# A change to a kernel

A Trainium2 kernel in Tile. Each change is traced through the code before it is run; then its result is given, and at the end why.

## The inputs

From the reference program:

~~~python
kernel_name = 'mk_gnn_preln_d4_gnn_r8_9f9e7b'
~~~

The reference program's inputs, by name, type and shape:

~~~text
x: float32 [512, 512]
src: int32 [16384]
dst: int32 [16384]
L0_gnn_Wq: float32 [512, 512]
L0_gnn_bq: float32 [512]
L0_gnn_Wk: float32 [512, 512]
L0_gnn_bk: float32 [512]
L0_gnn_Wv: float32 [512, 512]
L0_gnn_bv: float32 [512]
L0_gnn_Wo: float32 [512, 512]
L0_gnn_bo: float32 [512]
L0_gnn_W1: float32 [512, 1024]
L0_gnn_b1: float32 [1024]
L0_gnn_W2: float32 [1024, 512]
L0_gnn_b2: float32 [512]
L0_gnn_g1: float32 [512]
L0_gnn_be1: float32 [512]
L0_gnn_g2: float32 [512]
L0_gnn_be2: float32 [512]
L1_gnn_wc: float32 [512, 512]
L1_gnn_wn: float32 [512, 512]
L1_gnn_bias: float32 [512]
L2_gnn_gate_W: float32 [512, 4]
L2_gnn_gate_b: float32 [4]
L2_gnn_Wl: float32 [4, 2, 512, 512]
L2_gnn_bl: float32 [4, 2, 512]
L2_gnn_Wr: float32 [4, 2, 512, 512]
L3_gnn_W: float32 [512, 512]
L3_gnn_b: float32 [512]
~~~

## The kernel

This version passes the check below. Parts that the changes do not touch are left out, as marked.

~~~python
from contextlib import ExitStack
import concourse.bass as bass
import concourse.tile as tile
from concourse import mybir
from concourse.masks import make_identity
from concourse._compat import with_exitstack
F32 = mybir.dt.float32
F16 = mybir.dt.float16
BF16 = mybir.dt.bfloat16
R = mybir.dt.float32r
I32 = mybir.dt.int32
AF = mybir.ActivationFunctionType
ALU = mybir.AluOpType
AX = mybir.AxisListType
PSUM = bass.MemoryType.PSUM
P = 128
N = 512
D = 512
E = 16384
NB = N // P
KB = D // P
H = 8
HD = D // H
FF = 2 * D
FB = FF // P
NX = 4
NCH = E // P
EPS = 1e-5
DIGIT = 3
M = N // 2
FAR = 2.0 ** 13
LEAST = 2.0 ** -64
# ... lines 33 to 37 left out
):
    nc = tc.nc
    const = ctx.enter_context(tc.tile_pool(name="const", bufs=1))
    wpool = ctx.enter_context(tc.tile_pool(name="wpool", bufs=5))
    bcp = ctx.enter_context(tc.tile_pool(name="bcp", bufs=6))
    small = ctx.enter_context(tc.tile_pool(name="small", bufs=4))
    rows = ctx.enter_context(tc.tile_pool(name="rows", bufs=2))
    ps_mm = tc.alloc_tile_pool(name="ps_mm", bufs=2, space=PSUM)
    ps_lo = tc.alloc_tile_pool(name="ps_lo", bufs=2, space=PSUM)
    ps_sc = tc.alloc_tile_pool(name="ps_sc", bufs=1, space=PSUM)
    banks = [(ps_mm, "mm"), (ps_mm, "mm"), (ps_lo, "lo")]
    taken = [0]
    def bank(name):
        pool, tag = banks[taken[0] % len(banks)]
        taken[0] += 1
        return pool.tile([P, 512], F32, tag=tag, name=name)
    nc.scalar.preload_act_table_set("natural_log_exp_and_others")
    sd_i = const.tile([P, 2, NCH], I32, name="sd_i")
    xs = const.tile([P, NB, D], F32, name="xs")
    nc.sync.dma_start(sd_i[:, 0, :], src.rearrange("(p c) -> p c", p=P))
    nc.scalar.dma_start(sd_i[:, 1, :], dst.rearrange("(p c) -> p c", p=P))
    nc.sync.dma_start(xs[:, 0, :], x[0:P, :])
    nc.scalar.dma_start(xs[:, 1, :], x[P:2 * P, :])
    vec_r = const.tile([40, P], F32, name="vec_r")
    BQ, BK, B1, BL, G1, BE1 = 0, 4, 8, 16, 32, 36
    def load_vecs():
        at = 0
        for v in (bq, bk, b1, *(bl[e, 0] for e in range(NX)), g1, be1):
            n = v.shape[0] // P
            nc.sync.dma_start(vec_r[at:at + n, :], v.rearrange("(r c) -> r c", c=P))
            at += n
        assert at == 40
    def load_w(ap, name, q=nc.sync):
        t = wpool.tile([P, KB, 512], F32, tag="w", name=name)
        q.dma_start(t, ap.rearrange("(k p) f -> p k f", p=P))
        return t
    def load_bc(v, name):
        t = bcp.tile([P, 512], F32, tag="bc", name=name)
        nc.sync.dma_start(t, bass.AP(tensor=v.tensor, offset=v.offset, ap=[[0, P], [1, 512]]))
        return t
    wk = load_w(Wk, "wk")
    wq = load_w(Wq, "wq", nc.scalar)
    for b in (2, 3):
        nc.sync.dma_start(xs[:, b, :], x[b * P:(b + 1) * P, :])
    load_vecs()
    wv = load_w(Wv, "wv")
    bv_b = load_bc(bv, "bv_b")
    gw = const.tile([P, KB, NX], F32, name="gw")
    nc.sync.dma_start(gw, gate_W.rearrange("(k p) e -> p k e", p=P))
    gb = const.tile([P, NX], F32, name="gb")
# ... lines 88 to 94 left out
    ones = const.tile([P, 1], F32, name="ones")
    nc.vector.memset(ones, 1.0)
    iota_h = const.tile([P, M], F16, name="iota_h")
    iota8 = const.tile([P, P, 8], F16, name="iota8")
    with tc.tile_pool(name="iotap", bufs=1) as iotap:
        iota8_i = iotap.tile([P, P, 8], I32, name="iota8_i")
        nc.gpsimd.iota(iota8_i, pattern=[[1, P], [0, 8]], base=0, channel_multiplier=0)
        nc.vector.tensor_copy(iota8, iota8_i)
        iota_i = iotap.tile([P, M], I32, name="iota_i")
        nc.gpsimd.iota(iota_i, pattern=[[1, M]], base=0, channel_multiplier=0)
        nc.gpsimd.tensor_copy(iota_h, iota_i)
    ident = const.tile([P, P], F32, name="ident")
    make_identity(nc, ident)
    minus_r = const.tile([P, P], R, name="minus_r")
    nc.vector.tensor_scalar(minus_r, ident, -1.0, None, op0=ALU.mult)
    ones_f = const.tile([P, P], F32, name="ones_f")
    nc.vector.memset(ones_f, 1.0)
    ones_r = const.tile([P, P], R, name="ones_r")
    nc.vector.tensor_copy(ones_r, ones_f)
    tri_i = const.tile([P, NX, NX], I32, name="tri_i")
    nc.gpsimd.iota(tri_i, pattern=[[1, NX], [-1, NX]], base=0, channel_multiplier=0)
    tri = const.tile([P, NX, NX], F32, name="tri")
    nc.vector.tensor_scalar(tri, tri_i, 0.0, None, op0=ALU.is_gt)
    h = const.tile([P, NB, D], F32, name="h")
    hT = const.tile([P, KB, N], F32, name="hT")
    def rsqrt_begin(ve, n, name):
        lv = small.tile([P, n], F32, tag=f"lv{n}", name=f"lv_{name}")
        nc.scalar.activation(lv, ve, AF.Ln)
        r0 = small.tile([P, n], F32, tag=f"r0{n}", name=f"r0_{name}")
        nc.scalar.activation(r0, lv, AF.Exp, scale=-0.5)
        return ve, r0, n, name
    def rsqrt_end(ve, r0, n, name):
        t = small.tile([P, n], F32, tag=f"nt{n}", name=f"nt_{name}")
        nc.vector.tensor_mul(t, r0, r0)
        nc.vector.tensor_mul(t, t, ve)
        nc.vector.tensor_scalar(t, t, -0.5, 1.5, op0=ALU.mult, op1=ALU.add)
        rs = small.tile([P, n], F32, tag=f"rs{n}", name=f"rs_{name}")
        nc.vector.tensor_mul(rs, t, r0)
        return rs
    def stats_begin(some, name):
        n = len(some)
        mv = small.tile([P, n, 2], F32, tag=f"mv{n}", name=f"mv_{name}")
        for i, row in enumerate(some):
            st = small.tile([P, 6], F32, tag="st", name=f"st_{name}_{i}")
            nc.vector.bn_stats(st, row)
            nc.vector.bn_aggr(mv[:, i, :], st)
        ve = small.tile([P, n], F32, tag=f"ve{n}", name=f"ve_{name}")
        nc.vector.tensor_scalar(ve, mv[:, :, 1], EPS, None, op0=ALU.add)
        return mv, rsqrt_begin(ve, n, name)
    def stats_end(begun):
        return begun[0], rsqrt_end(*begun[1])
    def stats(some, name):
        return stats_end(stats_begin(some, name))
    def norm_relu_begin(blocks, name):
        mv, begun = stats_begin([xs[:, b, :] for b in blocks], f"{name}{blocks[0]}")
        ts = []
        for i, b in enumerate(blocks):
            t = rows.tile([P, D], F32, tag="r0", name=f"nr_{name}{b}")
            nc.vector.tensor_scalar(t, xs[:, b, :], mv[:, i, 0:1], 0.0, op0=ALU.subtract, op1=ALU.max)
            ts.append(t)
        return ts, begun
    def norm_relu_end(blocks, name, begun, first=None):
        rs = rsqrt_end(*begun[1])
        for i, b in enumerate(blocks):
            nc.scalar.activation(h[:, b, :], begun[0][i], AF.Copy, scale=rs[:, i:i + 1])
            if first is not None:
                nc.scalar.activation(first, begun[0][i], AF.Copy, scale=rs[:, i:i + 1])
    def norm_relu(blocks, name, first=None):
        norm_relu_end(blocks, name, norm_relu_begin(blocks, name), first)
    def turn(dst_t, src_t, b, name):
        p = bank(f"tp_{name}{b}")
        for k in range(KB):
            nc.tensor.transpose(p[:, k * P:(k + 1) * P], src_t[:, b, k * P:(k + 1) * P], ident)
        nc.scalar.copy(dst_t[:, :, b * P:(b + 1) * P], p.rearrange("p (k n) -> p k n", k=KB))
    def mm(p, pairs):
        for i, (a, c) in enumerate(pairs):
            nc.tensor.matmul(p, a, c, start=(i == 0), stop=(i == len(pairs) - 1))
    def blk(t, k, j):
        return t[:, k, j * P:(j + 1) * P]
    vecs = const.tile([P, 40], F32, name="vecs")
    ffp = tc.alloc_tile_pool(name="ffp", bufs=1)
    att = tc.alloc_tile_pool(name="att", bufs=1)
    qT = att.tile([P, KB, N], F32, name="qT")
    kT = att.tile([P, KB, N], F32, name="kT")
    v = att.tile([P, NB, D], F32, name="v")
    none = att.tile([P, NB, N], F32, name="none")
    deg = const.tile([P, NB + 2], F32, name="deg")
    sq = const.tile([P, 2 * NB], F32, name="sq")
    deg_p = ctx.enter_context(tc.tile_pool(name="deg_p", bufs=1, side="right", reuse_waits="tile"))
    C = deg_p.tile([P, NB, N], R, name="C")
    ideg_b = deg_p.tile([P, N], F32, name="ideg_b")
    cnt = deg_p.tile([P, NB], F32, name="cnt")
    ct_p = tc.alloc_tile_pool(name="ct_p", bufs=1, side="right")
    CT = ct_p.tile([P, NB, N], R, name="CT")
    W = N // 2
    LEFT, RIGHT = slice(0, W), slice(W, N)
    def first_norm(blocks, begun):
        mv, rs = stats_end(begun)
        nb = small.tile([P, 2], F32, tag="nb", name=f"nb{blocks[0]}")
        nc.vector.scalar_tensor_tensor(nb, mv[:, :, 0], -1.0, rs, op0=ALU.mult, op1=ALU.mult)
        for i, b in enumerate(blocks):
            nc.scalar.activation(h[:, b, :], xs[:, b, :], AF.Relu, bias=nb[:, i:i + 1], scale=rs[:, i:i + 1])
    def project_mm(w, off, j, cols):
        p = bank(f"pqk{off}_{j}_{cols.start}")[:, :W]
        mm(p, [(blk(w, k, j), hT[:, k, cols]) for k in range(KB)])
        return p
    def project_out(p, t, off, j, cols):
        nc.scalar.activation(t[:, j, cols], p, AF.Identity, bias=vecs[:, off + j:off + j + 1])
    def project(w, t, off, j, cols):
        project_out(project_mm(w, off, j, cols), t, off, j, cols)
    AHEAD = 12
    cps = ps_lo.tile([P, M], F32, tag="lo", name="cps")
    ohp = tc.alloc_tile_pool(name="ohp", bufs=8)
    ohd = {}
    by_act = {}
    def row_act(c):
        if c < NCH and c % 16 in (5, 10, 15):
            dist = ohp.tile([P, M], F16, tag="dist", bufs=2, name=f"dist{c}")
            nc.scalar.activation(dist, iota_h, AF.Abs, bias=nsrc[:, c:c + 1])
            by_act[c] = ohp.tile([P, M], BF16, tag="oha", bufs=5, name=f"oha{c}")
            nc.scalar.activation(by_act[c], dist, AF.Relu, bias=dw_f[:, c:c + 1], scale=ndw[:, c:c + 1])
    def count(c):
        if c % 8 == 0:
            ohd[0] = ohp.tile([P, P, 8], F16, tag="ohd", bufs=3, name=f"ohd{c}")
            nc.vector.tensor_tensor(ohd[0], iota8, dlow_h[:, None, c:c + 8].to_broadcast([P, P, 8]), op=ALU.is_equal)
        if c in by_act:
            ohs = by_act.pop(c)
        else:
            ohs = ohp.tile([P, M], BF16, tag="ohs", name=f"ohs{c}")
            nc.vector.tensor_scalar(ohs, iota_h, src_f[:, c:c + 1], dw_f[:, c:c + 1],
                                    op0=ALU.is_equal, op1=ALU.mult)
        nc.tensor.matmul(cps, ohd[0][:, :, c % 8], ohs, start=(c == 0), stop=(c == NCH - 1))
    def turn_vecs():
        pv = bank("pv")
        nc.tensor.transpose(pv[:, :40], vec_r, ident[:40, :40])
        nc.scalar.copy(vecs, pv[:, :40])
    def place(i):
        hf, b = divmod(i, NB)
        return hf, b, slice(hf * W, (hf + 1) * W)
    psc, sm, far, rz, aps = {}, {}, {}, {}, {}
    def scores(i):
        hf, b, cols = place(i)
        psc[i] = ps_sc.tile([P, H, W], F32, tag="sc", name=f"psc{i}")
        for j in range(KB):
            for g in range(2):
                o = g * HD
                nc.tensor.matmul(psc[i][:, 4 * g + j, :], kT[o:o + HD, j, b * P:(b + 1) * P], qT[o:o + HD, j, cols],
                                 start=(j % 2 == 0), stop=True, skip_group_check=True)
    def maximum(i):
        hf, b, cols = place(i)
        if i == 0:
            m = rows.tile([P, D], F32, tag="r1", name="m0")[:, :W]
        else:
            m = soft.tile([P, W], F32, tag="m", name=f"m{i}")
        nc.vector.tensor_reduce(m, psc[i].rearrange("p h n -> p n h"), axis=AX.X, op=ALU.max)
        sm[i] = (soft.tile([P, H, W], F32, tag="s", bufs=3, name=f"s{i}"), m)
    def maximum_far(i):
        hf, b, cols = place(i)
        far[i] = soft.tile([P, W], R, tag="mr", name=f"mr{i}")
        nc.vector.tensor_add(far[i], sm[i][1], none[:, b, cols])
    def minus_max(i):
        for g in range(H // 2):
            nc.tensor.matmul(psc[i][:, 2 * g:2 * g + 2, :], minus_r, far[i][:, None, :].to_broadcast([P, 2, W]),
                             start=False, stop=True, skip_group_check=True)
    def exponent(i):
        s, m = sm[i]
        for g in (slice(0, 4), slice(4, 8)):
            nc.scalar.activation(s[:, g, :], psc[i][:, g, :], AF.Exp, scale=1.0 / 8.0)
    def squares(i):
        _, m = sm[i]
        nc.scalar.activation(m, m, AF.Square, accum_out=sq[:, i:i + 1])
    def total(i):
        s, _ = sm[i]
        za = soft.tile([P, 4, W], F32, tag="za", bufs=2, name=f"za{i}")
        nc.vector.tensor_add(za, s[:, 0:4, :], s[:, 4:8, :])
        nc.vector.tensor_add(za[:, 0:2, :], za[:, 0:2, :], za[:, 2:4, :])
        z = za[:, 2, :]
        nc.vector.scalar_tensor_tensor(z, za[:, 0, :], H * LEAST, za[:, 1, :], op0=ALU.max, op1=ALU.add)
        r = soft.tile([P, 1, W], F32, tag="r", name=f"r{i}")
        nc.scalar.activation(r[:, 0, :], z, AF.Ln)
        nc.scalar.activation(r[:, 0, :], r[:, 0, :], AF.Exp, scale=-1.0)
        rz[i] = (z, r)
    def weight(i):
        z, r = rz[i]
        nc.vector.scalar_tensor_tensor(z, z, -1.0, r[:, 0, :], op0=ALU.mult, op1=ALU.mult)
        nc.vector.scalar_tensor_tensor(r[:, 0, :], z, 2.0, r[:, 0, :], op0=ALU.add, op1=ALU.mult)
        rz[i] = r
    def spread(i):
        s, _ = sm[i]
        nc.vector.scalar_tensor_tensor(s, s, LEAST, rz[i].to_broadcast([P, H, W]), op0=ALU.max, op1=ALU.mult)
    def gather(i):
        hf, b, cols = place(i)
        s, _ = sm[i]
        if b == 0:
            aps[hf] = [ps_lo.tile([P, 2, W], F32, tag="lo", name=f"aps{hf}_{k}") for k in range(2)]
        for j in range(KB):
            for g in range(2):
                o = g * HD
                nc.tensor.matmul(aps[hf][j // 2][o:o + HD, j % 2, :], v[:, b, (2 * j + g) * HD:(2 * j + g + 1) * HD],
                                 s[:, 4 * g + j, :], start=(b == 0 and j % 2 == 0), stop=(b == NB - 1),
                                 skip_group_check=True)
    def v_mm(b, p=None, ks=range(KB)):
        p = bank(f"pv{b}") if p is None else p
        for k in ks:
            nc.tensor.matmul(p, blk(hT, k, b), wv[:, k, :], start=(k == 0), stop=(k == KB - 1))
        return p
    def v_add(b, p):
        nc.vector.tensor_add(v[:, b, :], p, bv_b)
    def add_bo(b):
        nc.vector.tensor_add(h[:, b, :], h[:, b, :], bo_b)
    def heads_out(hf):
        for k in range(2):
            nc.scalar.copy(qT[:, 2 * k:2 * k + 2, hf * W:(hf + 1) * W], aps[hf][k])
    def wo_mm(b, p, ks):
        for k in ks:
            nc.tensor.matmul(p, blk(qT, k, b), wo[:, k, :], start=(k == 0), stop=(k == KB - 1))
    def residual(p, b, name):
        y = rows.tile([P, D], F32, tag="r0", name=f"{name}{b}")
        nc.vector.tensor_add(y, p, h[:, b, :])
        return y
    def count_turn(b):
        p = bank(f"pc{b}")
        for j in range(NB):
            nc.tensor.transpose(p[:, j * P:(j + 1) * P], blk(CT, j, b).bitcast(F32), ident)
        return lambda: nc.scalar.activation(C[:, b, :], p, AF.Copy, accum_out=cnt[:, b:b + 1])
    def norm1(b, y, mv, rs, i=0):
        nc.vector.tensor_scalar(h[:, b, :], y, mv[:, i, 0:1], rs[:, i:i + 1], op0=ALU.subtract, op1=ALU.mult)
    def turn1(hf):
        ps = [bank(f"tp_h1_{hf}_{i}").rearrange("p (k n) -> p k n", k=2) for i in range(2)]
        for i in range(2):
            for k in range(KB):
                nc.tensor.transpose(ps[k // 2][:, k % 2, i * P:(i + 1) * P], h[:, 2 * hf + i, k * P:(k + 1) * P], ident)
        for k in range(KB):
            nc.scalar.activation(hT[:, k, hf * W:(hf + 1) * W], ps[k // 2][:, k % 2, :], AF.Identity,
                                 bias=vecs[:, BE1 + k:BE1 + k + 1], scale=vecs[:, G1 + k:G1 + k + 1])
    def affine1(b):
        nc.vector.tensor_mul(h[:, b, :], h[:, b, :], g1_b)
        nc.vector.tensor_add(h[:, b, :], h[:, b, :], be1_b)
    ffT = {}
    def ff_up_mm(hf, f):
        if f == 0:
            ffT[hf] = ffp.tile([P, FB, W], F32, tag="ffT", name=f"ffT{hf}")
        p = bank(f"pff{hf}_{f}").rearrange("p (i n) -> p i n", i=2)
        for i in range(2):
            mm(p[:, i, :], [(blk(w1[f // 4], k, (f + i) % 4), hT[:, k, hf * W:(hf + 1) * W]) for k in range(KB)])
        return p
    def ff_up_out(hf, f, p):
        for i in range(2):
            nc.scalar.activation(ffT[hf][:, f + i, :], p[:, i, :], AF.Relu,
                                 bias=vecs[:, B1 + f + i:B1 + f + i + 1])
    def ff_up(hf, f):
        ff_up_out(hf, f, ff_up_mm(hf, f))
    def ff_down(b, p, fs):
        c = (b % 2) * P
        for f in fs:
            nc.tensor.matmul(p, ffT[b // 2][:, f, c:c + P], w2[f // 4][:, f % 4, :], start=(f == 0), stop=(f == FB - 1))
    def norm2_a(b, y):
        mv, begun = stats_begin([y], f"l2_{b}")
        t = rows.tile([P, D], F32, tag="r1", name=f"t2_{b}")
        nc.vector.scalar_tensor_tensor(t, y, mv[:, 0, 0:1], g2_b, op0=ALU.subtract, op1=ALU.mult)
        return t, begun
    def norm2_b(b, t, begun):
        rs = rsqrt_end(*begun)
        nc.vector.scalar_tensor_tensor(xs[:, b, :], t, rs, xs[:, b, :], op0=ALU.mult, op1=ALU.add)
        return norm_relu_begin((b,), "n1_")
    def norm2_c(b, begun):
        norm_relu_end((b,), "n1_", begun)
    def add_be2(b):
        nc.vector.tensor_add(xs[:, b, :], xs[:, b, :], be2_b)
    top = const.tile([P, 1], F32, name="top")
    def digits(b):
        di = soft.tile([P, 2, M], I32, tag="di", bufs=4, name=f"di{b}")
        for g in range(2):
            at = DIGIT * (2 * b + g)
            if 2 * b + g < 2 * NB - 1:
                nc.vector.tensor_scalar(di[:, g, :], vi, at, (1 << DIGIT) - 1,
                                        op0=ALU.logical_shift_right, op1=ALU.bitwise_and)
            else:
                nc.vector.tensor_scalar(di[:, g, :], vi, at, None, op0=ALU.logical_shift_right)
                nc.vector.tensor_reduce(top, di[:, g, :], axis=AX.X, op=ALU.max)
                nc.vector.tensor_scalar(deg[:, NB:NB + 1], top, float(1 << DIGIT), float(4 * E),
                                        op0=ALU.is_ge, op1=ALU.mult)
        di = di.rearrange("p g n -> p (g n)")
        nc.vector.tensor_scalar(none[:, b, :], di, 0.0, FAR, op0=ALU.is_equal, op1=ALU.mult)
        return lambda: nc.scalar.activation(CT[:, b, :], di, AF.Copy, accum_out=deg[:, b:b + 1])
    def score_check():
        most = const.tile([P, 1], F32, name="most")
        nc.vector.tensor_reduce(most, sq, axis=AX.X, op=ALU.max)
        nc.vector.tensor_scalar(deg[:, NB + 1:NB + 2], most, 2.0 ** 34, float(4 * E), op0=ALU.is_ge, op1=ALU.mult)
    def check_mm():
        pall = bank("pall")
        nc.tensor.matmul(pall[:1, :NB + 2], ones, deg, start=True, stop=True)
        return pall
    def check_out(pall):
        total = const.tile([1, 1], F32, name="total")
        nc.vector.tensor_reduce(total, pall[:1, :NB + 2], axis=AX.X, op=ALU.add)
        nc.vector.tensor_scalar(flag, total, float(E), None, op0=ALU.not_equal)
    ET = mybir.EngineType
    with tc.manual_schedule(engines={ET.PE, ET.DVE, ET.Activation}):
        pk = {}
        first = [(wk, kT, BK, j, LEFT) if i == 0 else (wq, qT, BQ, j, LEFT) for j in range(KB) for i in range(2)]
        first += [(wk, kT, BK, j, RIGHT) for j in range(2)]
        slow_i = const.tile([P, NCH], I32, name="slow_i")
        nc.vector.tensor_scalar(slow_i, sd_i[:, 0, :], M - 1, None, op0=ALU.bitwise_and)
        src_f = const.tile([P, NCH], F32, name="src_f")
        nc.vector.tensor_copy(src_f, slow_i)
        dlow_i = const.tile([P, NCH], I32, name="dlow_i")
        nc.vector.tensor_scalar(dlow_i, sd_i[:, 1, :], P - 1, None, op0=ALU.bitwise_and)
        dlow_h = const.tile([P, NCH], F16, name="dlow_h")
        nc.vector.tensor_copy(dlow_h, dlow_i)
        shi = const.tile([P, NCH], I32, name="shi")
        nc.vector.tensor_scalar(shi, sd_i[:, 0, :], 8, None, op0=ALU.logical_shift_right)
        dw_i = const.tile([P, NCH], I32, name="dw_i")
# ... lines 408 to 412 left out
        nsrc = const.tile([P, NCH], F32, name="nsrc")
        nc.vector.tensor_scalar(nsrc, src_f, -1.0, None, op0=ALU.mult)
        ndw = const.tile([P, NCH], F32, name="ndw")
        nc.vector.tensor_scalar(ndw, dw_f, -1.0, None, op0=ALU.mult)
        for c in range(NCH):
            if c == 3:
                begun = stats_begin([xs[:, b, :] for b in (0, 1)], "n0_0")
                for i in range(c, AHEAD + c):
                    row_act(i)
            if c == 6:
                first_norm((0, 1), begun)
            if c in (11, 13):
                turn(hT, h, (c - 11) // 2, "h0_")
            if c == 16:
                begun = stats_begin([xs[:, b, :] for b in (2, 3)], "n0_2")
            if c == 19:
                turn_vecs()
            if c == 20:
                first_norm((2, 3), begun)
            if c in (27, 30):
                turn(hT, h, 2 + (c - 27) // 3, "h0_")
            i, at = divmod(c - 17, 9)
            if 0 <= i < len(first):
                w, t, off, j, cols = first[i]
                if at == 0:
                    pk[i] = project_mm(w, off, j, cols)
                elif at == 5:
                    project_out(pk[i], t, off, j, cols)
            if c == NCH - 8:
                scores(0)
            if c >= 3:
                row_act(c + AHEAD)
            count(c)
        ohp.release()
        soft = tc.alloc_tile_pool(name="soft", bufs=2, reuse_waits="tile")
        vi = soft.tile([P, M], I32, tag="vi", bufs=1, name="vi")
        banks[:] = [(ps_mm, "mm")]
        maximum(0)
        pk = [project_mm(wk, BK, j, RIGHT) for j in (3, 2)]
# ... lines 452 to 456 left out
        project_out(pk[0], kT, BK, 3, RIGHT)
# ... lines 458 to 460 left out
        project_out(pk[1], kT, BK, 2, RIGHT)
# ... lines 462 to 479 left out
        p = project_mm(wq, BQ, 2, RIGHT)
        project_out(p, qT, BQ, 2, RIGHT)
# ... lines 482 to 484 left out
        p = project_mm(wq, BQ, 3, RIGHT)
# ... lines 486 to 489 left out
        project_out(p, qT, BQ, 3, RIGHT)
        exponent(2)
        weight(1)
        spread(1)
        p = project_mm(wq, BQ, 0, RIGHT)
        project_out(p, qT, BQ, 0, RIGHT)
        scores(3)
        total(2)
        p = project_mm(wq, BQ, 1, RIGHT)
        project_out(p, qT, BQ, 1, RIGHT)
        gather(1)
        maximum(3)
# ... lines 502 to 535 left out
        ys = [residual(pw[0], 0, "y")]
        st = [stats_begin(ys[:1], "l1_0")]
        wo_mm(1, pw[1], range(KB))
        spread(4)
        rs = [stats_end(st[0])]
        ys.append(residual(pw[1], 1, "y"))
        st.append(stats_begin(ys[1:], "l1_1"))
        scores(6)
        gather(4)
# ... lines 545 to 572 left out
        ps_x = tc.alloc_tile_pool(name="ps_x", bufs=4, space=PSUM, reuse_waits="tile")
# ... lines 574 to 604 left out
        y = residual(pw[0], 2, "y")
        st = stats_begin([y], "l1_2")
        n1 = norm2_b(0, *a2)
        norm1(2, y, *stats_end(st))
        y = residual(pw[1], 3, "y")
        st = stats_begin([y], "l1_3")
        norm2_c(0, n1)
        norm1(3, y, *stats_end(st))
# ... lines 613 to 632 left out
        ideg = const.tile([P, NB], F32, name="ideg")
        icnt = const.tile([P, NB], F32, name="icnt")
        nanf = const.tile([P, NB], F32, name="nanf")
        nc.vector.tensor_scalar(ideg, deg[:, :NB], 1.0, None, op0=ALU.max)
        nc.vector.reciprocal(ideg, ideg)
        isd1 = const.tile([P, NB], F32, name="isd1")
        nc.vector.tensor_scalar(isd1, deg[:, :NB], 1.0, None, op0=ALU.add)
        rs4 = rsqrt_end(*rsqrt_begin(isd1, NB, "isd"))
        isd = const.tile([P, NB], F32, name="isd")
# ... lines 642 to 648 left out
        banks[:] = [(ps_mm, "mm")]
        turn(hT, h, 0, "h2_")
        turn(hT, h, 1, "h2_")
        banks[:] = [(ps_x, "x")]
        p2, p3 = bank("pf22"), bank("pf23")
# ... lines 654 to 664 left out
    ps = tc.alloc_tile_pool(name="ps", bufs=8, space=PSUM, reuse_waits="tile")
    banks[:] = [(ps, "ps")]
    ffp.release()
    def split_hi(hi, lo, full):
        nc.scalar.copy(hi, full)
        return lambda: nc.vector.tensor_sub(lo, full, hi.bitcast(F32))
    def split(hi, lo, full):
        split_hi(hi, lo, full)()
    main = ctx.enter_context(tc.tile_pool(name="main", bufs=1, reuse_waits="tile"))
    two = ctx.enter_context(tc.tile_pool(name="two", bufs=2, reuse_waits="tile"))
    ws = ctx.enter_context(tc.tile_pool(name="ws", bufs=4, reuse_waits="tile"))
    uu = ctx.enter_context(tc.tile_pool(name="uu", bufs=6, reuse_waits="tile"))
    def quarter(t, a, b):
        return t[:, 2 * a:2 * a + 2, W * b:W * (b + 1)]
    def left_steps(t, s, keep=None):
        a11, a12, a21, a22 = (quarter(t, j, i) for i in range(2) for j in range(2))
        last = a21 if keep is None else keep
        return (a11, a12, s[:, 2], a22, s[:, 0], s[:, 1], last), [
            lambda: nc.vector.tensor_add(s[:, 0], a21, a22),
            lambda: nc.vector.tensor_sub(s[:, 1], s[:, 0], a11),
            lambda: nc.vector.tensor_sub(last, a11, a21),
            lambda: nc.vector.tensor_sub(s[:, 2], a12, s[:, 1])]
    def right_steps(t, s, keep=None):
        b11, b12, b21, b22 = (quarter(t, i, j) for i in range(2) for j in range(2))
        last = b12 if keep is None else keep
        return (b11, b21, b22, s[:, 2], s[:, 0], s[:, 1], last), [
            lambda: nc.vector.tensor_sub(s[:, 0], b12, b11),
            lambda: nc.vector.tensor_sub(s[:, 1], b22, s[:, 0]),
            lambda: nc.vector.tensor_sub(last, b22, b12),
            lambda: nc.vector.tensor_sub(s[:, 2], b21, s[:, 1])]
    def all_of(factors, steps):
        for step in steps:
            step()
        return factors
    def left_sums(*a):
        return all_of(*left_steps(*a))
    def right_sums(*a):
        return all_of(*right_steps(*a))
    def halves(name):
        return bank(name).rearrange("p (m n) -> p m n", m=2)
    def product(p, i, some, fresh=False):
        for m in range(2):
            for l, r in some:
                for k in range(2):
                    nc.tensor.matmul(p[:, m, :], l[i][:, k, m * P:(m + 1) * P], r[i][:, k, :], start=fresh,
                                     stop=(k == 1), skip_group_check=True)
                    fresh = False
    def plus(x, p, y=None):
        t = uu.tile([P, 2, W], F32, tag="u", name="u_sum") if y is None else y
        nc.vector.tensor_add(t, p, x)
        return t
    def seven(name, terms, first, result):
        pa, pb, pc = (halves(f"{name}_{i}") for i in "abc")
        for t in range(len(terms)):
            for p, i in ((pa, 0), (pb, 5), (pc, 4)):
                product(p, i, terms[t:t + 1], t == 0)
        left, right = first(pa)
        u2 = plus(right, pb, None)
        product(pb, 6, terms)
# ... lines 724 to 731 left out
    def sums_tile(name):
        return ws.tile([P, 3, 2, W], F32, tag="ws", name=f"ws_{name}")
    def weights0(e):
        l = []
        for nm, src_w in (("wr0", Wr), ("wl0", Wl)):
            w = load_w(src_w[e, 0], f"{nm}_{e}")
            l.append(left_sums(w, sums_tile(f"{nm}_{e}")))
        return l
    wcs, wns = load_w(wc, "wcs"), load_w(wn, "wns")
    bias1_b = load_bc(bias1, "bias1_b")
    pair = main.tile([P, 2, NB, D], F32, tag="pair", name="pair")
    beta = pair.bitcast(R)
    hs = main.tile([P, 2, NB, D], R, tag="hs", name="hs")
    def beta_quarter(i, j, value):
        return split_hi(*(beta[:, g, 2 * i:2 * i + 2, j * W:(j + 1) * W] for g in range(2)), value)
    def add_bias1(b):
        nc.vector.tensor_add(xs[:, b, :], xs[:, b, :], bias1_b)
    def alpha_mm(b):
        p = bank(f"pal{b}")
        mm(p, [(blk(hT, k, b), wcs[:, k, :]) for k in range(KB)])
        return lambda: nc.vector.tensor_add(xs[:, b, :], p, xs[:, b, :])
    def gamma_mm(b, p=None, some=range(NB)):
        p = bank(f"psu{b}") if p is None else p
        for j in some:
            for i in range(2):
                nc.tensor.matmul(p, blk(CT, j, b), beta[:, i, j, :], start=(j == 0 and i == 0),
                                 stop=(j == NB - 1 and i == 1))
        return lambda: nc.vector.scalar_tensor_tensor(xs[:, b, :], p, icnt[:, b:b + 1], xs[:, b, :],
                                                      op0=ALU.mult, op1=ALU.add)
    def gamma_begin(b):
        return norm_relu_begin((b,), "n2_")
    def gamma_end(b, begun):
        norm_relu_end((b,), "n2_", begun, hs[:, 0, b, :])
    def hs_low(b):
        nc.vector.tensor_sub(hs[:, 1, b, :], h[:, b, :], hs[:, 0, b, :].bitcast(F32))
    def turn_pe(b):
        p = bank(f"tp_h3_{b}")
        for k in range(KB):
            nc.tensor.transpose(p[:, k * P:(k + 1) * P], h[:, b, k * P:(k + 1) * P], ident)
        return lambda: nc.scalar.copy(hT[:, :, b * P:(b + 1) * P], p.rearrange("p (k n) -> p k n", k=KB))
    def gates_mm(b):
        mm(pg[:, b * NX:(b + 1) * NX], [(blk(hT, k, b), gw[:, k, :]) for k in range(KB)])
    def around_mm(b):
        for k in range(KB):
            for i in range(2):
                nc.tensor.matmul(pag[k], blk(hs[:, i, :, :], b, k), C[:, b, :], start=(b == 0 and i == 0),
                                 stop=(b == NB - 1 and i == 1))
    with tc.manual_schedule(engines={ET.PE, ET.DVE, ET.Activation}):
        RB, rb = right_steps(wns, sums_tile("wns"))
        ub, last = (uu.tile([P, 2, W], F32, tag="u", name=n) for n in ("u_first", "u_last"))
        L, ls = left_steps(hT, sums_tile("hT"), last)
        B = [(L, RB)]
# ... lines 784 to 876 left out
        spair = main.tile([P, 2, NB, D], F32, tag="pair", name="sums")
        sums = spair.rearrange("p g s (k n) -> p g s k n", k=2)
        agT = main.tile([P, KB, N], F32, tag="agT", name="agT")
        XR = [right_sums(hT, sums[:, 0, 0:3], sums[:, 0, 3])]
# ... lines 881 to 885 left out
    te_p = ctx.enter_context(tc.tile_pool(name="te_p", bufs=1, side="right", reuse_waits="tile"))
    def copied(p):
        t = uu.tile([P, 2, W], F32, tag="u", name="u_first")
        nc.scalar.copy(t, p)
        return t, t
    eTs = {}
    def weights1(e):
        wl = load_w(Wl[e, 1], f"wl1_{e}")
        wr = load_w(Wr[e, 1], f"wr1_{e}")
        b = load_bc(bl[e, 1], f"bl_b{e}")
        l = right_sums(wl, sums_tile(f"wl1_{e}"))
        r = right_sums(wr, sums_tile(f"wr1_{e}")) if e < NX - 1 else wr
        return l, r, b
    def hidden(e, ws0):
        eT = two.tile([P, KB, N], F32, tag="eT", name=f"eT{e}")
        def result(i, j, value):
            v = value(None)
            for m in range(2):
                o = BL + e * KB + 2 * i + m
                nc.scalar.activation(eT[:, 2 * i + m, j * W:(j + 1) * W], v[:, m, :], AF.Relu, bias=vecs[:, o:o + 1])
        seven(f"pe{e}", [(ws0[0], XR[0]), (ws0[1], XR[1])], copied, result)
        eTs[e] = eT
    def gates():
        lg = main.tile([P, NB, NX], F32, name="lg")
        nc.vector.tensor_add(lg, pg[:, :NB * NX].rearrange("p (b e) -> p b e", e=NX),
                             gb[:, None, :].to_broadcast([P, NB, NX]))
        rank = main.tile([P, NB, NX], F32, name="rank")
        for b in range(NB):
            lj = lg[:, b, None, :].to_broadcast([P, NX, NX])
            li = lg[:, b, :, None].to_broadcast([P, NX, NX])
            ra = small.tile([P, NX, NX], F32, tag="ra", name=f"ra{b}")
            rb = small.tile([P, NX, NX], F32, tag="rb", name=f"rb{b}")
# ... lines 918 to 922 left out
        gt = main.tile([P, NB, NX], F32, name="gt")
        g4 = main.tile([P, NB], F32, name="g4")
# ... lines 925 to 927 left out
        z4 = main.tile([P, NB], F32, name="z4")
# ... lines 929 to 933 left out
    def close(e, b, t, zz, gt):
        q = bank(f"pq{e}_{b}")
        mm(q, [(blk(C, a, b), zz[:, i, a, :]) for a in range(NB) for i in range(2)])
        nc.vector.scalar_tensor_tensor(t, q, ideg[:, b:b + 1], t, op0=ALU.mult, op1=ALU.add)
        r = rows.tile([P, D], F32, tag="r1", name=f"re{e}_{b}")
        nc.scalar.activation(r, t, AF.Relu, scale=gt[:, b, e:e + 1])
        nc.vector.tensor_add(xs[:, b, :], xs[:, b, :], r)
    scratch = h.rearrange("p s (k n) -> p s k n", k=2)
    def outer(e, w, gt):
        wl, wr, bl_b = w
        eT = eTs[e]
        L = left_sums(eT, scratch[:, 0:3], scratch[:, 3])
        zz = main.tile([P, 2, NB, D], R, tag="hs", name=f"zz{e}")
        def result_z(i, j, value):
            v = value(None)
            hi, lo = (zz[:, g, 2 * i:2 * i + 2, j * W:(j + 1) * W] for g in range(2))
            split(hi, lo, v)
        seven(f"pz{e}", [(L, wl)], copied, result_z)
        te = te_p.tile([P, NB, D], F32, tag="te", name=f"te{e}")
        if e < NX - 1:
            bias = [bl_b[:, None, j * W:(j + 1) * W].to_broadcast([P, 2, W]) for j in range(2)]
            def first_o(p):
                ts = []
                for j in range(2):
                    t = uu.tile([P, 2, W], F32, tag="u", name=f"u_b{e}_{j}")
                    nc.vector.tensor_add(t, p, bias[j])
                    ts.append(t)
                return ts
            def result_o(i, j, value):
                t = te[:, 2 * i:2 * i + 2, j * W:(j + 1) * W]
                if (i, j) == (0, 0):
                    nc.vector.tensor_add(t, value(None), bias[0])
                else:
                    value(t)
# ... lines 968 to 980 left out
    def weighted(b, w3, b3_b, gs):
        p = bank(f"ph{b}")
        mm(p, [(blk(hT, k, b), w3[:, k, :]) for k in range(KB)])
        t = rows.tile([P, D], F32, tag="r0", name=f"th{b}")
        nc.vector.tensor_add(t, p, b3_b)
        gg = rows.tile([P, D], F32, tag="r1", name=f"gg{b}")
        nc.scalar.activation(gs[:, 0, b, :], t, AF.Copy, scale=isd[:, b:b + 1])
        nc.scalar.activation(gg, t, AF.Copy, scale=isd[:, b:b + 1])
        nc.vector.tensor_sub(gs[:, 1, b, :], gg, gs[:, 0, b, :].bitcast(F32))
    def sums_of(p, b, some, gs):
        for c in some:
            for i in range(2):
                nc.tensor.matmul(p, blk(C, c, b), gs[:, i, c, :], start=(c == 0 and i == 0),
                                 stop=(c == NB - 1 and i == 1))
    def out_of(p, b, parts):
        r = rows.tile([P, D], F32, tag="r1", name=f"rm{b}")
        o = uu.tile([P, 2, W], F32, tag="u", name=f"o{b}").rearrange("p m n -> p (m n)")
        n = D // parts
        for i in range(parts):
            c = slice(i * n, (i + 1) * n)
            nc.scalar.activation(r[:, c], p[:, c], AF.Relu, scale=isd[:, b:b + 1])
            nc.vector.tensor_add(o[:, c], r[:, c], xs[:, b, c])
            q = (nc.sync, nc.scalar)[i]
            q.dma_start(out[b * P:(b + 1) * P, c], o[:, c])
    with tc.manual_schedule(engines={ET.PE}):
# ... lines 1006 to 1022 left out
        gs = main.tile([P, 2, NB, D], R, tag="hs", name="gs")
# ... lines 1024 to 1047 left out
):
    nc = tc.nc
    const = ctx.enter_context(tc.tile_pool(name="const", bufs=1))
    wpool = ctx.enter_context(tc.tile_pool(name="wpool", bufs=5))
    bcp = ctx.enter_context(tc.tile_pool(name="bcp", bufs=6))
    ohp = ctx.enter_context(tc.tile_pool(name="ohp", bufs=8))
    small = ctx.enter_context(tc.tile_pool(name="small", bufs=4))
    rows = ctx.enter_context(tc.tile_pool(name="rows", bufs=3))
    ps_acc = ctx.enter_context(tc.tile_pool(name="ps_acc", bufs=4, space=PSUM))
    ps = ctx.enter_context(tc.tile_pool(name="ps", bufs=4, space=PSUM))
    def bank(name):
        return ps.tile([P, 512], F32, tag="ps", name=name)
    sd_i = const.tile([P, 2, NCH], I32, name="sd_i")
    nc.sync.dma_start(sd_i[:, 0, :], src.rearrange("(p c) -> p c", p=P))
    nc.sync.dma_start(sd_i[:, 1, :], dst.rearrange("(p c) -> p c", p=P))
    xs = const.tile([P, NB, D], F32, name="xs")
    for b in range(NB):
        nc.sync.dma_start(xs[:, b, :], x[b * P:(b + 1) * P, :])
    vec_r = const.tile([32, P], F32, name="vec_r")
    at = 0
# ... lines 1068 to 1072 left out
    BQ, BK, B1, BL = 0, 4, 8, 16
    def load_w(ap, name):
        t = wpool.tile([P, KB, 512], F32, tag="w", name=name)
        nc.sync.dma_start(t, ap.rearrange("(k p) f -> p k f", p=P))
        return t
    def load_bc(v, name):
        t = bcp.tile([P, 512], F32, tag="bc", name=name)
        nc.sync.dma_start(t, bass.AP(tensor=v.tensor, offset=v.offset, ap=[[0, P], [1, 512]]))
        return t
    wq = load_w(Wq, "wq")
    wk = load_w(Wk, "wk")
    wv = load_w(Wv, "wv")
    bv_b = load_bc(bv, "bv_b")
    gw = const.tile([P, KB, NX], F32, name="gw")
    nc.sync.dma_start(gw, gate_W.rearrange("(k p) e -> p k e", p=P))
    gb = const.tile([P, NX], F32, name="gb")
# ... lines 1089 to 1091 left out
    ident = const.tile([P, P], F32, name="ident")
    make_identity(nc, ident)
    ones = const.tile([P, 1], F32, name="ones")
    nc.vector.memset(ones, 1.0)
    iota_i = const.tile([P, N], I32, name="iota_i")
    nc.gpsimd.iota(iota_i, pattern=[[1, N]], base=0, channel_multiplier=0)
    iota_h = const.tile([P, N], F16, name="iota_h")
    nc.vector.tensor_copy(iota_h, iota_i)
    tri_i = const.tile([P, NX, NX], I32, name="tri_i")
    nc.gpsimd.iota(tri_i, pattern=[[1, NX], [-1, NX]], base=0, channel_multiplier=0)
    tri = const.tile([P, NX, NX], F32, name="tri")
    nc.vector.tensor_scalar(tri, tri_i, 0.0, None, op0=ALU.is_gt)
    sd_f = const.tile([P, 2, NCH], F32, name="sd_f")
    nc.vector.tensor_copy(sd_f, sd_i)
    h = const.tile([P, NB, D], F32, name="h")
    hT = const.tile([P, KB, N], F32, name="hT")
    def stats(row, name):
        st = small.tile([P, 6], F32, tag="st", name=f"st_{name}")
        nc.vector.bn_stats(st, row)
        mv = small.tile([P, 2], F32, tag="mv", name=f"mv_{name}")
        nc.vector.bn_aggr(mv, st)
        ve = small.tile([P, 1], F32, tag="ve", name=f"ve_{name}")
        nc.vector.tensor_scalar(ve, mv[:, 1:2], EPS, None, op0=ALU.add)
        sq = small.tile([P, 1], F32, tag="sq", name=f"sq_{name}")
        nc.scalar.activation(sq, ve, AF.Sqrt)
        rs = small.tile([P, 1], F32, tag="rs", name=f"rs_{name}")
        nc.vector.reciprocal(rs, sq)
        return mv, rs
    def norm_relu(b, name):
        mv, rs = stats(xs[:, b, :], f"{name}{b}")
        t = rows.tile([P, D], F32, tag="r0", name=f"nr_{name}{b}")
        nc.vector.tensor_scalar(t, xs[:, b, :], mv[:, 0:1], 0.0, op0=ALU.subtract, op1=ALU.max)
        nc.scalar.activation(h[:, b, :], t, AF.Copy, scale=rs)
    def turn(dst_t, src_t, b, name):
        p = bank(f"tp_{name}{b}")
        for k in range(KB):
            nc.tensor.transpose(p[:, k * P:(k + 1) * P], src_t[:, b, k * P:(k + 1) * P], ident)
        nc.scalar.copy(dst_t[:, :, b * P:(b + 1) * P], p.rearrange("p (k n) -> p k n", k=KB))
    def mm(p, pairs):
        for i, (a, c) in enumerate(pairs):
            nc.tensor.matmul(p, a, c, start=(i == 0), stop=(i == len(pairs) - 1))
    def blk(t, k, j):
        return t[:, k, j * P:(j + 1) * P]
    vecs = const.tile([P, 32], F32, name="vecs")
# ... lines 1136 to 1138 left out
    cps = [ps_acc.tile([P, 512], F32, tag="acc", name=f"cps{j}") for j in range(NB)]
    for c in range(NCH):
        ohs = ohp.tile([P, N], F16, tag="ohs", name=f"ohs{c}")
        nc.vector.tensor_scalar(ohs, iota_h, sd_f[:, 0, c:c + 1], None, op0=ALU.is_equal)
        ohd = ohp.tile([P, N], F16, tag="ohd", name=f"ohd{c}")
# ... lines 1144 to 1149 left out
    CT = const.tile([P, NB, N], F32, name="CT")
    mask = const.tile([P, NB, N], F16, name="mask")
    deg = const.tile([P, NB], F32, name="deg")
# ... lines 1153 to 1155 left out
    def layer0():
        with tc.tile_pool(name="att", bufs=1) as att, tc.tile_pool(name="att2", bufs=2) as att2:
            qT = att.tile([P, KB, N], F32, name="qT")
            kT = att.tile([P, KB, N], F32, name="kT")
            v = att.tile([P, NB, D], F32, name="v")
            aoT = att.tile([P, KB, N], F32, name="aoT")
# ... lines 1162 to 1170 left out
            aps = [ps_acc.tile([P, 512], F32, tag="acc", name=f"aps{j}") for j in range(KB)]
            def av(b, s):
                for hh in range(H):
                    o = (hh % 2) * HD
                    nc.tensor.matmul(aps[hh // 2][o:o + HD, :], v[:, b, hh * HD:(hh + 1) * HD], s[:, hh, :],
                                     start=(b == 0), stop=(b == NB - 1), skip_group_check=True)
            before = None
            for b in range(NB):
                s = att2.tile([P, H, N], F32, name=f"s{b}", tag="s")
# ... lines 1180 to 1185 left out
                m = att.tile([P, 4, N], F32, name=f"m{b}", tag="tree")
# ... lines 1187 to 1191 left out
                z = att.tile([P, 4, N], F32, name=f"z{b}", tag="tree")
# ... lines 1193 to 1206 left out
            for b in range(NB):
                p = bank(f"pwo{b}")
                mm(p, [(blk(aoT, k, b), wo[:, k, :]) for k in range(KB)])
                y = rows.tile([P, D], F32, tag="r0", name=f"y{b}")
                nc.vector.tensor_add(y, p, h[:, b, :])
                mv, rs = stats(y, f"l1_{b}")
                t = rows.tile([P, D], F32, tag="r1", name=f"t{b}")
# ... lines 1214 to 1216 left out
    def adjacency(ahT, ah):
        for j in range(NB):
            nc.gpsimd.tensor_scalar(ahT[:, j, :], CT[:, j, :], ideg[:, j:j + 1], None, op0=ALU.mult)
        for b in range(NB):
            p = bank(f"pah{b}")
            for j in range(NB):
                nc.tensor.transpose(p[:, j * P:(j + 1) * P], ahT[:, j, b * P:(b + 1) * P], ident)
            nc.scalar.copy(ah[:, b, :], p)
    layer0()
    main = ctx.enter_context(tc.tile_pool(name="main", bufs=1))
    two = ctx.enter_context(tc.tile_pool(name="two", bufs=2))
    ideg = const.tile([P, NB], F32, name="ideg")
    nc.vector.tensor_scalar(ideg, deg, 1.0, None, op0=ALU.max)
    nc.vector.reciprocal(ideg, ideg)
    isd = const.tile([P, NB], F32, name="isd")
# ... lines 1232 to 1237 left out
    cnt = const.tile([P, NB], F32, name="cnt")
    nc.vector.tensor_copy(cnt, pcnt[:, :NB])
    icnt = const.tile([P, NB], F32, name="icnt")
    nc.vector.tensor_scalar(icnt, cnt, 1.0, None, op0=ALU.max)
    nc.vector.reciprocal(icnt, icnt)
    nanf = const.tile([P, NB], F32, name="nanf")
    nc.vector.reciprocal(nanf, cnt)
    nc.vector.tensor_scalar(nanf, nanf, 0.0, None, op0=ALU.mult)
    ahT = main.tile([P, NB, N], F32, tag="beta", name="ahT")
    ah = main.tile([P, NB, N], F32, name="ah")
# ... lines 1248 to 1253 left out
    ffT = main.tile([P, FB, N], F32, name="ffT")
# ... lines 1255 to 1263 left out
    for b in range(NB):
        p = bank(f"pf2{b}")
        mm(p, [(blk(ffT, f, b), w2[f // 4][:, f % 4, :]) for f in range(FB)])
        y = rows.tile([P, D], F32, tag="r0", name=f"y2{b}")
        nc.vector.tensor_add(y, p, h[:, b, :])
        mv, rs = stats(y, f"l2_{b}")
        t = rows.tile([P, D], F32, tag="r1", name=f"t2{b}")
# ... lines 1271 to 1277 left out
    beta = main.tile([P, NB, D], F32, tag="beta", name="beta")
# ... lines 1279 to 1296 left out
    lg = main.tile([P, NB, NX], F32, name="lg")
    nc.vector.tensor_add(lg, pg[:, :NB * NX].rearrange("p (b e) -> p b e", e=NX),
                         gb[:, None, :].to_broadcast([P, NB, NX]))
    rank = main.tile([P, NB, NX], F32, name="rank")
    for b in range(NB):
        lj = lg[:, b, None, :].to_broadcast([P, NX, NX])
        li = lg[:, b, :, None].to_broadcast([P, NX, NX])
        ra = small.tile([P, NX, NX], F32, tag="ra", name=f"ra{b}")
        rb = small.tile([P, NX, NX], F32, tag="rb", name=f"rb{b}")
# ... lines 1306 to 1310 left out
    gt = main.tile([P, NB, NX], F32, name="gt")
    g4 = main.tile([P, NB], F32, name="g4")
# ... lines 1313 to 1315 left out
    z4 = main.tile([P, NB], F32, name="z4")
# ... lines 1317 to 1320 left out
    agT = main.tile([P, KB, N], F32, tag="agT", name="agT")
# ... lines 1322 to 1326 left out
    for e in range(NX):
# ... lines 1328 to 1335 left out
        eT = two.tile([P, KB, N], F32, tag="eT", name=f"eT{e}")
# ... lines 1337 to 1342 left out
        zz = two.tile([P, NB, D], F32, tag="zz", name=f"zz{e}")
# ... lines 1344 to 1347 left out
        for b in range(NB):
# ... lines 1349 to 1351 left out
            t = rows.tile([P, D], F32, tag="r0", name=f"te{e}_{b}")
            nc.vector.tensor_add(t, p, bl_b)
            r = rows.tile([P, D], F32, tag="r1", name=f"re{e}_{b}")
# ... lines 1355 to 1360 left out
    gg = main.tile([P, NB, D], F32, tag="agT", name="gg")
    for b in range(NB):
        p = bank(f"ph{b}")
        mm(p, [(blk(hT, k, b), w3[:, k, :]) for k in range(KB)])
        t = rows.tile([P, D], F32, tag="r0", name=f"th{b}")
        nc.vector.tensor_add(t, p, b3_b)
        nc.scalar.activation(gg[:, b, :], t, AF.Copy, scale=isd[:, b:b + 1])
    for b in range(NB):
        p = bank(f"pm{b}")
        mm(p, [(blk(ah, a, b), gg[:, a, :]) for a in range(NB)])
        t = rows.tile([P, D], F32, tag="r0", name=f"tm{b}")
        nc.vector.scalar_tensor_tensor(t, p, deg[:, b:b + 1], gg[:, b, :], op0=ALU.mult, op1=ALU.add)
        r = rows.tile([P, D], F32, tag="r1", name=f"rm{b}")
        nc.scalar.activation(r, t, AF.Relu, scale=isd[:, b:b + 1])
        o = rows.tile([P, D], F32, tag="r2", name=f"o{b}")
# ... lines 1376 to 1378 left out
def kernel_body(ctx, tc, *args):
    nc = tc.nc
    keep = ctx.enter_context(tc.tile_pool(name="keep", bufs=1))
    flag = keep.tile([1, 1], I32, name="flag")
    fast(tc, flag, *args)
    with tc.If(nc.values_load(flag[:1, :1], min_val=0, max_val=1) > 0):
        general(tc, *args)
_INS = ['x', 'src', 'dst', 'L0_gnn_Wq', 'L0_gnn_bq', 'L0_gnn_Wk', 'L0_gnn_bk', 'L0_gnn_Wv', 'L0_gnn_bv',
# ... lines 1387 to 1389 left out
_OUTS = [((512, 512), 'float32')]
def kernel(**inputs):
# ... lines 1392 to 1398 left out
    for name in _INS:
        a = _np.ascontiguousarray(inputs[name])
        arrays[f"in_{name}_dram"] = a
        args.append(nc.dram_tensor(f"in_{name}_dram", a.shape, _mybir.dt.from_np(a.dtype), kind="ExternalInput").ap())
    for i, (shape, dtype) in enumerate(_OUTS):
        dt = _mybir.dt.from_np(_np.dtype(dtype))
        args.append(nc.dram_tensor(f"out_{i}_dram", shape, dt, kind="ExternalOutput").ap())
# ... lines 1406 to 1411 left out
~~~

## The check

Each version is built for the chip and then run in the instruction-level simulator with its race detector on. The run must end, and the outputs must be finite and agree with the reference within bounds. A version can fail by a data race, a semaphore race, a deadlock, NaN or inf, wrong values, a read of memory that it has not written, or a refusal by the build. The simulator fills memory that was never written with NaN and refuses most reads of bytes that still belong to an earlier tile. Tile gives a tile its slot at its first write; tiles of one tag take their slots in the order in which the code first writes them, while other ready work may be reordered; a deadlock over slots is found when the kernel is built.

## Change 1, to the kernel above

~~~diff
--- before.py
+++ after.py
@@ -208,15 +208,17 @@
     ohd = {}
     by_act = {}
     def row_act(c):
-        if c < NCH and c % 16 in (5, 10, 15):
+        if 5 < c < NCH and c % 16 in (5, 10, 15):
             dist = ohp.tile([P, M], F16, tag="dist", bufs=2, name=f"dist{c}")
             nc.scalar.activation(dist, iota_h, AF.Abs, bias=nsrc[:, c:c + 1])
             by_act[c] = ohp.tile([P, M], BF16, tag="oha", bufs=5, name=f"oha{c}")
             nc.scalar.activation(by_act[c], dist, AF.Relu, bias=dw_f[:, c:c + 1], scale=ndw[:, c:c + 1])
+    def targets(c):
+        ohd[0] = ohp.tile([P, P, 8], F16, tag="ohd", bufs=3, name=f"ohd{c}")
+        nc.vector.tensor_tensor(ohd[0], iota8, dlow_h[:, None, c:c + 8].to_broadcast([P, P, 8]), op=ALU.is_equal)
     def count(c):
-        if c % 8 == 0:
-            ohd[0] = ohp.tile([P, P, 8], F16, tag="ohd", bufs=3, name=f"ohd{c}")
-            nc.vector.tensor_tensor(ohd[0], iota8, dlow_h[:, None, c:c + 8].to_broadcast([P, P, 8]), op=ALU.is_equal)
+        if c % 8 == 0 and c > 0:
+            targets(c)
         if c in by_act:
             ohs = by_act.pop(c)
         else:
@@ -393,7 +395,7 @@
     with tc.manual_schedule(engines={ET.PE, ET.DVE, ET.Activation}):
         pk = {}
         first = [(wk, kT, BK, j, LEFT) if i == 0 else (wq, qT, BQ, j, LEFT) for j in range(KB) for i in range(2)]
-        first += [(wk, kT, BK, j, RIGHT) for j in range(2)]
+        first += [(wk, kT, BK, j, RIGHT) for j in range(KB)]
         slow_i = const.tile([P, NCH], I32, name="slow_i")
         nc.vector.tensor_scalar(slow_i, sd_i[:, 0, :], M - 1, None, op0=ALU.bitwise_and)
         src_f = const.tile([P, NCH], F32, name="src_f")
@@ -414,15 +416,14 @@
         nc.vector.tensor_scalar(nsrc, src_f, -1.0, None, op0=ALU.mult)
         ndw = const.tile([P, NCH], F32, name="ndw")
         nc.vector.tensor_scalar(ndw, dw_f, -1.0, None, op0=ALU.mult)
+        begun = stats_begin([xs[:, b, :] for b in (0, 1)], "n0_0")
+        targets(0)
+        first_norm((0, 1), begun)
+        for i in range(AHEAD):
+            row_act(i)
         for c in range(NCH):
-            if c == 3:
-                begun = stats_begin([xs[:, b, :] for b in (0, 1)], "n0_0")
-                for i in range(c, AHEAD + c):
-                    row_act(i)
-            if c == 6:
-                first_norm((0, 1), begun)
-            if c in (11, 13):
-                turn(hT, h, (c - 11) // 2, "h0_")
+            if c in (3, 5):
+                turn(hT, h, (c - 3) // 2, "h0_")
             if c == 16:
                 begun = stats_begin([xs[:, b, :] for b in (2, 3)], "n0_2")
             if c == 19:
@@ -431,34 +432,32 @@
                 first_norm((2, 3), begun)
             if c in (27, 30):
                 turn(hT, h, 2 + (c - 27) // 3, "h0_")
-            i, at = divmod(c - 17, 9)
+            i, at = divmod(c - 8, 10)
             if 0 <= i < len(first):
                 w, t, off, j, cols = first[i]
                 if at == 0:
                     pk[i] = project_mm(w, off, j, cols)
                 elif at == 5:
                     project_out(pk[i], t, off, j, cols)
-            if c == NCH - 8:
+            if c == NCH - 24:
                 scores(0)
-            if c >= 3:
-                row_act(c + AHEAD)
+            row_act(c + AHEAD)
             count(c)
         ohp.release()
         soft = tc.alloc_tile_pool(name="soft", bufs=2, reuse_waits="tile")
         vi = soft.tile([P, M], I32, tag="vi", bufs=1, name="vi")
         banks[:] = [(ps_mm, "mm")]
         maximum(0)
-        pk = [project_mm(wk, BK, j, RIGHT) for j in (3, 2)]
+        p = project_mm(wq, BQ, 2, RIGHT)
         nc.vector.tensor_copy(vi, cps)
         d = [digits(0)]
         maximum_far(0)
         minus_max(0)
         squares(0)
-        project_out(pk[0], kT, BK, 3, RIGHT)
+        project_out(p, qT, BQ, 2, RIGHT)
         d.append(digits(1))
         d[0]()
         exponent(0)
-        project_out(pk[1], kT, BK, 2, RIGHT)
         d += [digits(2), digits(3)]
         pv = [v_mm(0)]
         scores(1)
@@ -477,17 +476,15 @@
         exponent(1)
         spread(0)
         v_add(1, pv[1])
-        p = project_mm(wq, BQ, 2, RIGHT)
-        project_out(p, qT, BQ, 2, RIGHT)
+        p = project_mm(wq, BQ, 3, RIGHT)
+        project_out(p, qT, BQ, 3, RIGHT)
         scores(2)
         gather(0)
         total(1)
-        p = project_mm(wq, BQ, 3, RIGHT)
         maximum(2)
         maximum_far(2)
         minus_max(2)
         squares(2)
-        project_out(p, qT, BQ, 3, RIGHT)
         exponent(2)
         weight(1)
         spread(1)
~~~

### Trace

1. The diff, in order.
   - `row_act`: the guard becomes `5 < c < NCH`, so chunk 5 drops out of the Activation route (tags `dist`, `oha`).
   - `targets(c)`: new function holding the `ohd` build (tag `ohd`, 3 slots). `count` calls it only for `c > 0`.
   - `first`: the RIGHT part for `wk` grows from 2 to 4 entries, so the list goes from 10 to 12.
   - Before the loop: `stats_begin`, `targets(0)`, `first_norm((0, 1), begun)` and `row_act` for 0..11 now stand ahead of chunk 0.
   - `turn` for blocks 0 and 1 moves from c = 11, 13 to c = 3, 5 (banks, `hT`).
   - The projections go from `divmod(c - 17, 9)` to `divmod(c - 8, 10)` (banks, `kT`, `qT`, `vecs`).
   - `scores(0)` moves from c = 120 to c = 104 (tag `sc`). `row_act(c + AHEAD)` loses its guard.
   - After the loop: the two `wk` RIGHT projections go, and `wq` RIGHT j = 2 and 3 each move earlier.

2. One-hot route. Does each chunk still get exactly one `ohs`? The preamble covers `row_act` 0..11, where only 10 qualifies. The loop then calls 12 at c = 0, 13 at c = 1, 15 at c = 3, up to 127 at c = 115; later calls fail `c < NCH`. Chunk 5 is absent from `by_act`, so `count(5)` takes the Vector branch. Each other qualifying chunk is made once and popped once. With a lead of 12, at most three `oha` tiles are pending against 5 slots, and each `dist` is consumed by the next instruction. This route closes.

3. `ohd`. `targets(0)` sets `ohd[0]` before `count(0)` reads `ohd[0][:, :, 0]`. `count(8)` calls `targets(8)`, and `count(120)` calls `targets(120)`. There are three slots, with one tile live at a time on the PE side. `dlow_h` and `iota8` are written above the call, so the operands are present.

4. First norm ahead of the loop. `xs` blocks 0 and 1 come from DMAs issued at the top. `first_norm` ends the statistics that `stats_begin` opened, so `begun` holds the right pair; it is reassigned at c = 16 and consumed at c = 20. `h[:, 0]` and `h[:, 1]` are therefore written before `turn` at c = 3 and 5. The rsqrt tags have 4 slots and two users here, so nothing blocks.

5. `hT` for the projections. Entry 0 at c = 8 reads `hT[:, k, 0:256]`, which is blocks 0 and 1, written at c = 3 and 5. The first RIGHT entry is i = 8, at c = 88; blocks 2 and 3 are turned at c = 27 and 30. The reads of `hT` come after its writes.

6. Trips of the projection schedule.
   - i = 0: matmul at c = 8, output at c = 13.
   - i = 1: c = 18 and 23.
   - i = 7: c = 78 and 83.
   - i = 11: c = 118 and 123, within the loop's last chunk 127.
   - `scores(0)` at c = 104 needs `kT` and `qT` LEFT, complete at c = 83. `scores(2)` and `scores(3)` need `kT` RIGHT, complete at c = 123.

   The destination data is in time.

7. The other operand of `project_out` is its bias:
   `nc.scalar.activation(t[:, j, cols], p, AF.Identity, bias=vecs[:, off + j:off + j + 1])`.
   Who writes `vecs`, and when? The tile is created by `vecs = const.tile([P, 40], F32, name="vecs")`. The one printed writer is in `turn_vecs`: `nc.scalar.copy(vecs, pv[:, :40])`. It is called under `if c == 19:`, which the diff carries as an unchanged context line.
   - Before: i = 0 starts at c = 17 and its output is at 17 + 5 = 22, after 19.
   - After: the output of i = 0 is at 8 + 5 = 13, six chunks before 19.

   So the first bias read, `vecs[:, 4:5]` (BK + 0), precedes the only write.

8. Can anything reorder this? The block is `tc.manual_schedule(engines={ET.PE, ET.DVE, ET.Activation})`, and both the read and the write are Activation instructions, so they stand in the written order. The Trainium skill (the PSUM page) says the ScalarE queue is strict FIFO. Dependency tracking sees no earlier writer of `vecs` at c = 13 and hence has nothing to wait for; the later copy can only become a write after that read. The DMA into `vec_r` fills a different tile and does not supply `vecs`. Lines 408 to 412 are unseen; they stand between `dw_i` and `nsrc`, where `dw_f` has to be made, and nothing printed points to a `vecs` write there.

9. Extent of the early read. Only i = 0 is hit, since i = 1 reads at c = 23. The affected output is `kT[:, 0, 0:256]`. The column has been given no data, and under the stated check never-written memory is NaN. If that were carried on, it would go into scores 0 and 1 and so into the softmax. The illegal read itself comes first, at c = 13.

10. PSUM during the loop. `banks` rotates mm, mm, lo, and `cps` holds one of the two lo slots.
    - c = 3 takes mm, c = 5 mm, c = 8 lo, drained by the read at c = 13.
    - c = 18 and 19 (`pv`) take mm, mm; c = 27 takes lo.
    - c = 28 and 30 take mm, mm.

    Each previous holder has its drain written before the reuse, so no cycle arises. `ps_sc` has one slot of [P, 8, 256] F32, 8 KiB or four banks, and `scores(0)` is its first user; 2 + 2 + 4 = 8 banks.

11. After the loop. `p = project_mm(wq, BQ, 2, RIGHT)` takes one mm slot and is drained by `project_out(p, qT, BQ, 2, RIGHT)` before `v_mm(0)`. j = 3 is drained at once, and j = 0, 1 follow unchanged. All four `qT` RIGHT blocks remain covered for the second half, and `kT` RIGHT j = 2, 3 now come from the loop. Lines 458 to 460 and 462 to 479 are partly left out and are not relied on.

12. Weighing. Steps 2 to 6, 10 and 11 show no fault. Step 7 is certain on every schedule because both instructions share one in-order queue: the bias column is read before its sole write. The forecast is a read of never-written memory at the first projection's output. NaN further on would be the same fault seen later, and a refusal while building is a lesser possibility because `vecs` has no slot yet at that read.

Verdict before the run: it reads memory that it has not written, or goes out of bounds (chance of passing: 4 in 100).

### Result

The version read memory that it had not written, or went out of bounds.

~~~text
RuntimeError: Attempt to read data for sbuf tensor vecs_167 (id: 40) accessed memory that's uninitialized
~~~

## Trying a fix

Step 7 found it: `vecs_167 (id: 40)` is the bias tile `vecs`, uninitialized at the c = 13 read because `turn_vecs` stands at c = 19. The repair must write it before 13. c = 11 does so and keeps the changed projection schedule.

~~~diff
--- before.py
+++ after.py
@@ -427,5 +427,5 @@
             if c == 16:
                 begun = stats_begin([xs[:, b, :] for b in (2, 3)], "n0_2")
-            if c == 19:
+            if c == 11:
                 turn_vecs()
             if c == 20:
~~~

At c = 11 the copy into `vecs` precedes the first bias read on the same engine. The bank order stays mm, mm, lo, mm, mm: `pv` is still the fourth or fifth request and its slot's former holder, the turn of c = 3, is drained. The transpose waits for the `vec_r` loads, which depend on nothing in the loop. The remaining risk is a second fault hidden behind this read, in the earlier `scores(0)` or the left-out lines. Chance of passing: 88 in 100.

The patched version passed the check.

The run confirms the write at c = 11 ahead of the c = 13 read; the patched version was not run on a chip. The patch cures the fault and gives up nothing of the change. "must write it before 13" is too strong: a later first output would do too. "still the fourth or fifth request" is wrong: `pv` was fifth and is now fourth.

## Why change 1 failed

The rule comes from the code's order: both `nc.scalar.copy(vecs, pv[:, :40])` and the bias read are Activation instructions under `manual_schedule`, so the written order stands and the write has to come first. In the kernel before the change the first output, at 17 + 5 = 22, came after 19. A chip would be harmed too (not run): the bias would be whatever those bytes held, and `kT[:, 0, 0:256]` would be wrong.

The trace in hindsight. Step 7 decided it, and step 8 closed the escape through reordering; both hold. Step 9 is incomplete: `kT[:, 0, 0:256]` also feeds `scores(4)` and `scores(5)`, since `place(i)` gives b = 0 and 1 there too. Step 8 rested partly on a guess about what the left-out lines 408 to 412 hold; the message fits it. The result settles step 12's doubt about a build refusal: the build accepted the read, and the simulator stopped it. The patched version passed with the other moves of the change in place, which agrees with the steps that found no fault in them.

To carry over. When a change moves a consumer earlier, or a producer later, list every operand of the consumer, bias and scale included, and check that the write which supplies each one stands before the first read in program order; within one trip, compare the order of the lines. This holds without a manual schedule too, since a write that the code places after a read of the same bytes waits for that read.
